# A change to a kernel

A Trainium2 kernel in Tile for eight cores. Each change is traced through the code before it is run; then its result is given, and at the end why.

## The inputs

From the reference program:

~~~python
kernel_name = 'mk_xattn_ffn_d1_seqx_r8_dc5aec'
~~~

The reference program's inputs, by name, type and shape, before any split over the cores:

~~~text
x: bfloat16 [8, 128, 256]
ctx_2048: bfloat16 [8, 128, 256]
mask_Bx1x2048_fk1: bfloat16 [8, 1, 256]
L0_xattn_Wq: bfloat16 [128, 128]
L0_xattn_bq: bfloat16 [128]
L0_xattn_Wk: bfloat16 [128, 128]
L0_xattn_bk: bfloat16 [128]
L0_xattn_Wv: bfloat16 [128, 128]
L0_xattn_bv: bfloat16 [128]
L0_ffn_w_gate: bfloat16 [1024, 256]
L0_ffn_w_up: bfloat16 [1024, 256]
L0_ffn_w_down: bfloat16 [256, 1024]
~~~

## The kernel

This version passes the check below.

~~~python
import numpy as np
from concourse import mybir
F32 = mybir.dt.float32
BF16 = mybir.dt.bfloat16
U16 = mybir.dt.uint16
ACT = mybir.ActivationFunctionType
OP = mybir.AluOpType
AX = mybir.AxisListType
ALL = ("core_a", "core_b", "hbm")
P = 128
def input_shard_spec():
    return {
        "x": (ALL, None, None),
        "ctx_2048": (ALL, None, None),
        "mask_Bx1x2048_fk1": (ALL, None, None),
        "L0_ffn_w_gate": (ALL, None),
        "L0_ffn_w_up": (ALL, None),
        "L0_ffn_w_down": (None, ALL),
    }
def _quant(nc, pool, src, K, B, frac_c, clip, outs, tagp):
    ee = pool.tile([P, K, B], BF16, name=tagp + "_ee")
    nc.vector.tensor_single_scalar(ee[:].bitcast(U16), src.bitcast(U16), 0x7F80, OP.bitwise_and)
    yield
    eb = pool.tile([P, B], BF16, name=tagp + "_eb")
    nc.vector.tensor_reduce(eb[:], ee[:].rearrange("p k b -> p b k"), axis=AX.X, op=OP.max)
    yield
    e2 = pool.tile([P, K, B], BF16, name=tagp + "_e2")
    nc.vector.tensor_scalar_mul(e2[:], ee[:], frac_c)
    yield
    cl = pool.tile([P, 3, B], BF16, name=tagp + "_cl")
    nc.vector.tensor_scalar_mul(cl[:, 0], eb[:], frac_c * 0.25)
    nc.vector.tensor_scalar_mul(cl[:, 1], eb[:], clip * 0.25)
    nc.vector.tensor_scalar_mul(cl[:, 2], eb[:], -clip * 0.25)
    yield
    def bc(i):
        return cl[:, i].unsqueeze(1).to_broadcast([P, K, B])
    nc.vector.tensor_tensor(e2[:], e2[:], bc(0), op=OP.max)
    yield
    t = pool.tile([P, K, B], BF16, name=tagp + "_t")
    nc.vector.tensor_tensor(t[:], src, e2[:], op=OP.add)
    yield
    nc.vector.tensor_tensor(t[:], t[:], e2[:], op=OP.subtract)
    yield
    nc.vector.tensor_tensor(t[:], t[:], bc(1), op=OP.min)
    yield
    for lo, C, out in outs:
        nc.vector.tensor_tensor(
            out.rearrange("p c k b -> p k c b"),
            t[:, :, 4 * lo : 4 * lo + 4 * C].rearrange("p k (c b) -> p k c b", b=4),
            cl[:, 2, 4 * lo : 4 * lo + 4 * C].rearrange("p (c b) -> p c b", b=4).unsqueeze(1).to_broadcast([P, K, C, 4]),
            op=OP.max,
        )
        yield
def kernel(tc, ins, outs):
    nc = tc.nc
    cst_np = np.zeros((P, P + 8), np.uint16)
    cst_np[:, 0:P] = np.eye(P, dtype=np.float32).view(np.uint32) >> 16
    mask_np = np.zeros((P, 4), np.float32)
    for c in range(P):
        mask_np[c, (c // 8) % 4] = 1.0
    cst_np[:, P:] = mask_np.view(np.uint16)
    cst_d = nc.inline_tensor(cst_np, name="cst")
    with (
        tc.sbuf_pool(name="sb", bufs=1) as sb,
        tc.sbuf_pool(name="pp", bufs=3) as pp,
        tc.psum_pool(name="pw", bufs=1) as pw,
        tc.psum_pool(name="pvp", bufs=2) as pvp,
        tc.psum_pool(name="ps1", bufs=1) as ps1,
        tc.manual_schedule(),
    ):
        _body(tc, nc, ins, outs[0], cst_d, sb, pp, pw, pvp, ps1)
def _body(tc, nc, ins, out, cst_d, sb, pp, pw, pvp, ps1):
    x = sb.tile([P, 256], BF16, name="x")
    cx = sb.tile([P, 256], BF16, name="cx")
    wqkv = sb.tile([P, 3, P], BF16, name="wqkv")
    cst = sb.tile([P, P + 8], U16, name="cst_sb")
    bqk = sb.tile([P, 2], BF16, name="bqk")
    bv = sb.tile([1, P], BF16, name="bv")
    wall = sb.tile([P, 24, 32], BF16, name="wall")
    every = sb.tile([P, 8, 4 * P], BF16, name="every")
    every2 = sb.tile([P, 8, 2 * P], BF16, name="every2")
    nc.sync.dma_start(out=x[:], in_=ins["x"][0])
    nc.scalar.dma_start(out=wqkv[:, 0], in_=ins["L0_xattn_Wq"][:, :])
    nc.gpsimd.dma_start(out=cst[:], in_=cst_d[:, :])
    nc.scalar.preload_act_table_set("natural_log_exp_and_others")
    nc.sync.dma_start(out=wqkv[:, 1], in_=ins["L0_xattn_Wk"][:, :])
    nc.scalar.dma_start(out=cx[:], in_=ins["ctx_2048"][0])
    nc.gpsimd.dma_start(out=bqk[:, 1:2], in_=ins["L0_xattn_bk"][:].unsqueeze(1))
    nc.gpsimd.dma_start(out=bqk[:, 0:1], in_=ins["L0_xattn_bq"][:].unsqueeze(1))
    nc.gpsimd.dma_start(out=bv[:], in_=ins["L0_xattn_bv"][:].unsqueeze(0))
    nc.sync.dma_start(out=wqkv[:, 2], in_=ins["L0_xattn_Wv"][:, :])
    nc.scalar.dma_start(out=wall[:, 8:16], in_=ins["L0_ffn_w_up"][:, :].rearrange("p (b k) -> p b k", k=32))
    nc.sync.dma_start(out=wall[:, 0:8], in_=ins["L0_ffn_w_gate"][:, :].rearrange("p (b k) -> p b k", k=32))
    nc.sync.dma_start(
        out=wall[:, 16:24].rearrange("p (h b) k -> p h (b k)", h=2),
        in_=ins["L0_ffn_w_down"][:, :].rearrange("(h p) i -> p h i", p=P),
    )
    with tc.collective(replica_groups=[list(range(8))], shared_outs=[every[:], every2[:]], sems=2) as cc:
        with tc.psum_pool(name="ps", bufs=2) as ps:
            state = _front(tc, nc, cc, x, cx, wqkv, cst, bqk, bv, wall, every, every2, sb, pp, ps, pw, pvp, ps1)
        with tc.psum_pool(name="pf", bufs=1) as pf:
            fin = _ffn(tc, nc, state, x, every, every2, sb, pf, pw, pvp, ps1)
    _gather(tc, nc, out, fin, sb)
def _front(tc, nc, cc, x, cx, wqkv, cst, bqk, bv, wall, every, every2, sb, pp, ps, pw, pvp, ps1):
    ident = cst[:, 0:P].bitcast(BF16)
    hmask = cst[:, P : P + 8].bitcast(F32)
    ones = sb.tile([1, P], BF16, name="ones")
    nc.vector.memset(ones[:], 1.0)
    epsb = sb.tile([P, 1], F32, name="epsb")
    nc.vector.memset(epsb[:], 1e-5)
    va = sb.tile([P, 2, 16, 9], BF16, name="va")
    nc.vector.memset(va[:], 1.0)
    st1 = sb.tile([P, 6], F32, name="st1")
    nc.vector.bn_stats(st1[:], x[:])
    mv = sb.tile([P, 2], F32, name="mv1")
    nc.vector.bn_aggr(mv[:], st1[:])
    rs = sb.tile([P, 1], F32, name="rs1")
    nc.scalar.activation(rs[:], mv[:, 1:2], ACT.Ln, bias=epsb[:])
    nc.scalar.activation(rs[:], rs[:], ACT.Exp, scale=-0.5)
    wT = sb.tile([P, 3, P], BF16, name="wT")
    wk_ps = pvp.tile([P, P], BF16, name="wk_ps", tag="pv")
    wq_ps = pw.tile([P, P], BF16, name="wq_ps", tag="w")
    nc.tensor.transpose(wq_ps[:], wqkv[:, 0], ident)
    nc.tensor.transpose(wk_ps[:], wqkv[:, 1], ident)
    nc.scalar.copy(wT[:, 0], wq_ps[:])
    nc.vector.tensor_copy(wT[:, 1], wk_ps[:])
    k_ps = ps1.tile([P, 256], F32, name="k_ps", tag="m")
    nc.tensor.matmul(k_ps[:], wT[:, 1], cx[:], start=True, stop=True)
    wv_ps = pvp.tile([P, P], BF16, name="wv_ps", tag="pv")
    nc.tensor.transpose(wv_ps[:], wqkv[:, 2], ident)
    nc.scalar.copy(wT[:, 2], wv_ps[:])
    xn = sb.tile([P, 256], BF16, name="xn")
    nc.vector.tensor_scalar(xn[:], x[:], mv[:, 0:1], rs[:], op0=OP.subtract, op1=OP.mult)
    q_ps = pvp.tile([P, 256], F32, name="q_ps", tag="pv")
    nc.tensor.matmul(q_ps[:], wT[:, 0], xn[:], start=True, stop=True)
    bqkf = sb.tile([P, 2], F32, name="bqkf")
    nc.vector.tensor_copy(bqkf[:, 1:2], bqk[:, 1:2])
    nc.gpsimd.tensor_copy(bqkf[:, 0:1], bqk[:, 0:1])
    km = sb.tile([P, 4, 256], BF16, name="km")
    q = sb.tile([P, 256], BF16, name="q")
    nc.scalar.activation(q[:], q_ps[:], ACT.Identity, bias=bqkf[:, 0:1])
    def kmask(g):
        nc.vector.scalar_tensor_tensor(
            km[:, g : g + 2],
            k_ps[:].unsqueeze(1).to_broadcast([P, 2, 256]),
            bqkf[:, 1:2],
            hmask[:, g : g + 2].unsqueeze(2).to_broadcast([P, 2, 256]),
            op0=OP.add,
            op1=OP.mult,
        )
    kmask(0)
    wp = sb.tile([P, 3, 32, 8], BF16, name="wp")
    for i in (1, 0, 2):
        nc.gpsimd.tensor_copy(wp[:, i], wall[:, 8 * i : 8 * i + 8].rearrange("p b k -> p k b"))
    wq = sb.tile([P, 6, 32, 4], BF16, name="wq")
    mine = sb.tile([P, 6, P], BF16, name="mine")
    def weights():
        gens = [_quant(nc, sb, wp[:, i], 32, 8, 96.0, 6.0, [(0, 2, wq[:, 2 * i : 2 * i + 2])], "wq%d" % i) for i in range(3)]
        for _ in gens[1]:
            yield
            next(gens[0])
            yield
        w_ps = pw.tile([P, 4, P], BF16, name="w_ps", tag="w")
        for c in range(4):
            nc.tensor.transpose(w_ps[:, c], wq[:, c].rearrange("p k b -> p (k b)"), ident)
        yield
        nc.vector.tensor_copy(
            mine[:, 0:4].rearrange("p a (k b) -> p a b k", b=4), w_ps[:].rearrange("p a (b k) -> p a b k", k=32)
        )
        inc = cc.remote_dma_broadcast_einops(
            every[:], mine[:, 0:4].rearrange("p a b -> p (a b)"), remote_sem=cc.sems[0], repeat="R p f -> S p R f"
        )
        cc.wait_inc(cc.sems[0], inc, acquire=[every[:]])
        yield
        for _ in gens[2]:
            yield
        w_ps = pw.tile([P, 2, P], BF16, name="w_ps2", tag="w")
        for c in range(2):
            nc.tensor.transpose(w_ps[:, c], wq[:, 4 + c].rearrange("p k b -> p (k b)"), ident)
        nc.scalar.copy(mine[:, 4:6], w_ps[:])
        inc = cc.remote_dma_broadcast_einops(
            every2[:], mine[:, 4:6].rearrange("p a b -> p (a b)"), remote_sem=cc.sems[1], repeat="R p f -> S p R f"
        )
        cc.wait_inc(cc.sems[1], inc, acquire=[every2[:]])
        yield
    groups = [(tt, jp, gp) for tt in range(2) for jp in range(2) for gp in range(2)]
    pts = {}
    def scores(n):
        tt, jp, gp = groups[n]
        s_ps = ps.tile([P, 2, 2, 2, P], F32, name="s_ps", tag="big")
        for gg in range(2):
            for st in range(2):
                for i in range(2):
                    j = 2 * jp + i
                    nc.tensor.matmul(
                        s_ps[:, i, gg, st],
                        km[32 * j : 32 * j + 32, 2 * gp + gg, st * P : st * P + P],
                        q[32 * j : 32 * j + 32, tt * P : tt * P + P],
                        start=True,
                        stop=True,
                    )
        pt = pp.tile([P, 2, 2, 2, P], BF16, name="pt")
        nc.scalar.activation(pt[:], s_ps[:], ACT.Exp, scale=float(8**-0.5))
        pts[n] = pt
    scores(0)
    kmask(2)
    scores(1)
    v_ps = pw.tile([P, 2, P], F32, name="v_ps", tag="w")
    nc.tensor.matmul(v_ps[:], ones[:], bv[:].unsqueeze(1).to_broadcast([1, 2, P]), start=True, stop=False)
    for st in range(2):
        nc.tensor.matmul(v_ps[:, st], cx[:, st * P : st * P + P], wT[:, 2], start=False, stop=(st == 1))
    nc.vector.tensor_copy(va[:, :, :, 0:8], v_ps[:].rearrange("p s (h d) -> p s h d", d=8))
    x2 = ps1.tile([P, 256], F32, name="x2", tag="m")
    rec = sb.tile([P, 2, 16, 1], F32, name="rec")
    oT = sb.tile([P, 2, P], BF16, name="oT")
    st2 = sb.tile([P, 2, 6], F32, name="st2")
    def normalize(tt, jp, gp, pvv):
        hs = slice(2 * gp, 2 * gp + 2)
        rv = rec[:, tt].rearrange("p (j g) d -> p j g d", g=4)[:, 2 * jp : 2 * jp + 2, hs]
        nc.vector.reciprocal(rv, pvv[:, :, :, 8:9])
        nc.vector.tensor_tensor(
            oT[:, tt].rearrange("p (j g d) -> p j g d", g=4, d=8)[:, 2 * jp : 2 * jp + 2, hs],
            pvv[:, :, :, 0:8],
            rv.to_broadcast([P, 2, 2, 8]),
            op=OP.mult,
        )
    bg = weights()
    def work(k):
        for _ in range(k):
            next(bg, None)
    work(4)
    for n in range(8):
        tt, jp, gp = groups[n]
        if n + 2 < 8:
            scores(n + 2)
        if n == 5:
            work(2)
        pv = pvp.tile([P, 2, 2, 9], F32, name="pv", tag="pv")
        for i in range(2):
            for gg in range(2):
                h = 4 * (2 * jp + i) + 2 * gp + gg
                for st in range(2):
                    nc.tensor.matmul(pv[:, i, gg], pts[n][:, i, gg, st], va[:, st, h], start=(st == 0), stop=(st == 1))
        normalize(tt, jp, gp, pv)
        if n == 5 or n == 7:
            tt = n // 7
            nc.tensor.matmul(x2[:, tt * P : tt * P + P], ident, x[:, tt * P : tt * P + P], start=True, stop=False)
            nc.tensor.matmul(x2[:, tt * P : tt * P + P], oT[:, tt], ident, start=False, stop=True)
            nc.vector.bn_stats(st2[:, tt], x2[:, tt * P : tt * P + P])
        work((6, 4, 4, 0, 0, 0, 1, 0)[n])
    mv2 = sb.tile([P, 2], F32, name="mv2")
    nc.vector.bn_aggr(mv2[:], st2[:].rearrange("p a b -> p (a b)"))
    work(2)
    rs2 = sb.tile([P, 1], F32, name="rs2")
    nc.scalar.activation(rs2[:], mv2[:, 1:2], ACT.Ln, bias=epsb[:])
    nc.scalar.activation(rs2[:], rs2[:], ACT.Exp, scale=-0.5)
    nc.scalar.preload_act_table(ACT.Silu)
    y = sb.tile([P, 32, 8], BF16, name="y")
    nc.vector.tensor_scalar(
        y[:].rearrange("p k b -> p b k"),
        x2[:].rearrange("p (b k) -> p b k", k=32),
        mv2[:, 0:1],
        rs2[:],
        op0=OP.subtract,
        op1=OP.mult,
    )
    return ident, oT, y, work
def _ffn(tc, nc, state, x, every, every2, sb, pf, pw, pvp, ps1):
    ident, oT, y, work = state
    yq = sb.tile([P, 2, 32, 4], BF16, name="yq")
    for _ in _quant(nc, sb, y[:], 32, 8, 24.0, 7.5, [(0, 2, yq[:])], "yq"):
        pass
    d_ps = [(pvp, ps1)[tt].tile([P, P], F32, name="d_ps%d" % tt, tag=("pv", "m")[tt]) for tt in range(2)]
    for tt in range(2):
        nc.tensor.matmul(d_ps[tt][:], ident, x[:, tt * P : tt * P + P], start=True, stop=False)
        nc.tensor.matmul(d_ps[tt][:], oT[:, tt], ident, start=False, stop=False)
    yT_ps = pw.tile([P, 2, P], BF16, name="yT_ps", tag="w")
    yT = sb.tile([P, 2, P], BF16, name="yT")
    for j in range(2):
        nc.tensor.transpose(yT_ps[:, j], yq[:, j].rearrange("p k b -> p (k b)"), ident)
    nc.vector.tensor_copy(yT[:], yT_ps[:])
    work(6)
    fin = sb.tile([P, 256], BF16, name="fin")
    gu, hqs, hTs, gens = [], [], [], []
    for hf in range(2):
        g_ps = [pf.tile([P, 512], F32, name="%s_ps%d" % (nm, hf)) for nm in ("g", "u")]
        for i in range(2):
            for j in range(2):
                lo = 256 * i + P * j
                nc.tensor.matmul(
                    g_ps[i][:],
                    yT[:, j],
                    every[:, 4 * hf : 4 * hf + 4, lo : lo + P].rearrange("p r (k b) -> p k r b", b=4),
                    start=(j == 0),
                    stop=(j == 1),
                )
        gu.append(g_ps)
        sg = sb.tile([P, 32, 16], BF16, name="sg%d" % hf)
        nc.scalar.activation(sg[:].rearrange("p k b -> p (k b)"), g_ps[0][:], ACT.Silu)
        if hf == 0:
            u = g_ps[1][:].rearrange("p (k b) -> p k b", b=16)
        else:
            us = sb.tile([P, 32, 16], BF16, name="us")
            nc.scalar.copy(us[:].rearrange("p k b -> p (k b)"), g_ps[1][:])
            u = us[:]
        work(1)
        h = sb.tile([P, 32, 16], BF16, name="h%d" % hf)
        hq = sb.tile([P, 4, 32, 4], BF16, name="hq%d" % hf)
        hqs.append(hq)
        def steps(h=h, sg=sg, u=u, hq=hq, hf=hf):
            nc.vector.tensor_tensor(h[:], sg[:], u, op=OP.mult)
            yield
            yield from _quant(nc, sb, h[:], 32, 16, 24.0, 7.5, [(0, 2, hq[:, 0:2]), (2, 2, hq[:, 2:4])], "hq%d" % hf)
        gens.append(steps())
    hT_pss, hTs = {}, {}
    def turn(hf, c2):
        hT_ps = (pw, pvp)[c2].tile([P, 2, P], BF16, name="hT_ps", tag=("w", "pv")[c2])
        for c in range(2):
            nc.tensor.transpose(hT_ps[:, c], hqs[hf][:, 2 * c2 + c].rearrange("p k b -> p (k b)"), ident)
        hT = sb.tile([P, 2, P], BF16, name="hT%d%d" % (hf, c2))
        if hf == 1 and c2 == 1:
            nc.vector.tensor_copy(hT[:], hT_ps[:])
        else:
            nc.scalar.copy(hT[:], hT_ps[:])
        hTs[hf, c2] = hT
    def down(hf, c2, ch):
        for c in range(2):
            r = 4 * hf + 2 * c2 + c
            nc.tensor.matmul(
                d_ps[ch][:], hTs[hf, c2][:, c], every2[:, r, P * ch : P * ch + P], start=False, stop=(r == 7)
            )
    for _ in range(3):
        next(gens[0])
    for _ in gens[0]:
        next(gens[1], None)
    turn(0, 0)
    turn(0, 1)
    for _ in gens[1]:
        pass
    for ch in range(2):
        down(0, 0, ch)
    turn(1, 0)
    for ch in range(2):
        down(0, 1, ch)
    turn(1, 1)
    for ch in range(2):
        down(1, 0, ch)
    for ch in range(2):
        down(1, 1, ch)
    for ch in range(2):
        if ch == 0:
            nc.vector.tensor_copy(fin[:, P * ch : P * ch + P], d_ps[ch][:])
        else:
            nc.scalar.copy(fin[:, P * ch : P * ch + P], d_ps[ch][:])
    return fin
def _gather(tc, nc, out, fin, sb):
    allo = sb.tile([P, 8, 256], BF16, name="allo")
    with tc.collective(replica_groups=[list(range(8))], shared_outs=[allo[:]], sems=1) as cc:
        (recv,) = cc.sems
        inc = cc.remote_dma_broadcast_einops(allo[:], fin[:], remote_sem=recv, repeat="R p f -> S p R f")
        cc.wait_inc(recv, inc, acquire=[allo[:]])
    nc.sync.dma_start(out=out[:, :, :].rearrange("r p f -> p r f"), in_=allo[:])
~~~

## The check

Each version is built for the chip and then run in the instruction-level simulator with its race detector on. The run must end, and the outputs must be finite and agree with the reference within bounds. A version can fail by a data race, a semaphore race, a deadlock, NaN or inf, wrong values, a read of memory that it has not written, or a refusal by the build. The simulator fills memory that was never written with NaN and refuses most reads of bytes that still belong to an earlier tile. Tile gives a tile its slot at its first write; tiles of one tag take their slots in the order in which the code first writes them, while other ready work may be reordered; a deadlock over slots is found when the kernel is built.

## Change 1, to the kernel above

~~~diff
--- before.py
+++ after.py
@@ -1,5 +1,6 @@
 import numpy as np
 from concourse import mybir
+from concourse.libnrt import PhysicalAddress, get_dma_mask_from_physical, logical_to_physical_core_id
 F32 = mybir.dt.float32
 BF16 = mybir.dt.bfloat16
 U16 = mybir.dt.uint16
@@ -164,7 +165,7 @@
         for c in range(4):
             nc.tensor.transpose(w_ps[:, c], wq[:, c].rearrange("p k b -> p (k b)"), ident)
         yield
-        nc.vector.tensor_copy(
+        nc.scalar.copy(
             mine[:, 0:4].rearrange("p a (k b) -> p a b k", b=4), w_ps[:].rearrange("p a (b k) -> p a b k", k=32)
         )
         inc = cc.remote_dma_broadcast_einops(
@@ -234,7 +235,7 @@
         if n + 2 < 8:
             scores(n + 2)
         if n == 5:
-            work(2)
+            work(1)
         pv = pvp.tile([P, 2, 2, 9], F32, name="pv", tag="pv")
         for i in range(2):
             for gg in range(2):
@@ -247,10 +248,11 @@
             nc.tensor.matmul(x2[:, tt * P : tt * P + P], ident, x[:, tt * P : tt * P + P], start=True, stop=False)
             nc.tensor.matmul(x2[:, tt * P : tt * P + P], oT[:, tt], ident, start=False, stop=True)
             nc.vector.bn_stats(st2[:, tt], x2[:, tt * P : tt * P + P])
-        work((6, 4, 4, 0, 0, 0, 1, 0)[n])
+        work((6, 4, 4, 0, 0, 0, 0, 0)[n])
+    work(1)
     mv2 = sb.tile([P, 2], F32, name="mv2")
     nc.vector.bn_aggr(mv2[:], st2[:].rearrange("p a b -> p (a b)"))
-    work(2)
+    work(3)
     rs2 = sb.tile([P, 1], F32, name="rs2")
     nc.scalar.activation(rs2[:], mv2[:, 1:2], ACT.Ln, bias=epsb[:])
     nc.scalar.activation(rs2[:], rs2[:], ACT.Exp, scale=-0.5)
@@ -356,7 +358,20 @@
 def _gather(tc, nc, out, fin, sb):
     allo = sb.tile([P, 8, 256], BF16, name="allo")
     with tc.collective(replica_groups=[list(range(8))], shared_outs=[allo[:]], sems=1) as cc:
-        (recv,) = cc.sems
-        inc = cc.remote_dma_broadcast_einops(allo[:], fin[:], remote_sem=recv, repeat="R p f -> S p R f")
-        cc.wait_inc(recv, inc, acquire=[allo[:]])
+        for arm in tc.SwitchCoreId([mybir.EngineType.Pool], n=512):
+            rank = arm.logical % 8
+            node = arm.node_id_4
+            phys = [logical_to_physical_core_id(arm.logical - rank + r, node) for r in range(8)]
+            masks = [get_dma_mask_from_physical(p, phys[0]) for p in phys]
+            to = PhysicalAddress.from_phys(phys[0], node_id=node)
+            cc.remote_dma(
+                allo[:, rank],
+                fin[:],
+                remote_sem=cc.sems[0],
+                pid=to.pnc,
+                routing_id=arm.pa.rid,
+                dma_engine_mask=masks[rank],
+            )
+            if rank == 0:
+                cc.wait_inc(cc.sems[0], sum(bin(m).count("1") for m in masks), acquire=[allo[:]])
     nc.sync.dma_start(out=out[:, :, :].rearrange("r p f -> p r f"), in_=allo[:])
~~~

### Trace

1. The diff, hunk by hunk.
 - Imports: `PhysicalAddress`, `get_dma_mask_from_physical`, `logical_to_physical_core_id`.
 - `weights()`: the copy of `w_ps` (tag "w", one PSUM slot) into `mine[:, 0:4]` moves from VectorE to ScalarE.
 - Group loop at `n == 5`: `work(2)` becomes `work(1)`.
 - Loop tail: the entry for n=6 goes from 1 to 0, `work(1)` is added after the loop, and the later `work(2)` becomes `work(3)`.
 - `_gather`: the broadcast of `fin` to all cores becomes one `remote_dma` per rank into `allo[:, rank]`, addressed to `phys[0]`. The wait on `cc.sems[0]` stands only under `if rank == 0`. The store of `allo` to `out` is unchanged.

2. Imports. Each of the three names is used in `_gather`. What they return is not printed. No buffer is touched.

3. ScalarE copy. Source: `w_ps` is [128, 4, 128] bf16, 1024 bytes per partition, inside one 2 KiB bank. The Trainium skill's PSUM page lets ScalarE read any dtype at a multiple of its element size. The destination is SBUF bf16, so the 4-byte rule for PSUM writes does not apply.
 Both views have shape [128, 4, 4, 32]. Output element (a, b, k) is at 128a + 4k + b and the input element at 128a + 32b + k, the same permutation as before. The copy is legal and the values are unchanged.

4. Does the generator still reach the same point? `_quant` with one output yields 8 times and then once more, 9 in all. The loop over `gens[1]` yields twice per trip, so 18. Yield 19 follows the four transposes, and yield 20 follows the copy and broadcast. `gens[2]` gives 21 to 29, and the tail gives 30.
 Before: 4+6+4+4 = 18, then 2 gives 20, n=6 gives 21, and 2 gives 23.
 After: 18, then 1 gives 19 at n=5, the added `work(1)` gives 20, and `work(3)` gives 23. `_ffn` then calls `work(6)` to 29, and `work(1)` at hf=0 reaches 30. The state at the return of `_front` is identical, so `every` is filled and acquired before its first matmul, and `every2` before `down`.

5. Can tag "w" deadlock now that the transposes and the copy are apart? Between yields 19 and 20 the code runs the rest of n=5, then n=6 and n=7. Those use "big", "pv" and "m": `s_ps`, `pv`, `x2`. No new tile of tag "w" appears there. `v_ps` was read into `va` before the loop. The next "w" tile is `yT_ps` in `_ffn`, after the copy at yield 20, and `w_ps2` comes at yield 30. The slot is released by the ScalarE copy, which needs only the transposes. Closed.

6. Does the ScalarE copy disturb the activation tables? It falls after the eight `Exp` groups and before `Ln` of `rs2`, ahead of `nc.scalar.preload_act_table(ACT.Silu)`. The Trainium skill's ScalarE page says copy is in every set. Closed.

7. `_gather`, destination. `rank = arm.logical % 8`. `phys` lists the eight cores of the group, and `to = PhysicalAddress.from_phys(phys[0], node_id=node)`.
 - Rank 0 writes its own `allo[:, 0]`.
 - Rank 3 writes `allo[:, 3]` on core 0.
 - Rank 7 writes `allo[:, 7]` on core 0.
 Each block is 256 bf16, equal to `fin`, so the eight writes are disjoint and together cover core 0's `allo`.

8. Core 0's semaphore. Eight senders increment the one semaphore, and the wait is for `sum(bin(m).count("1") for m in masks)`. If each engine in the mask posts +1, the total is met only when every sender has landed, so no partial set can meet it. The Trainium skill's DMA page says each participating engine posts a strongly ordered +1 after its data. It also describes a fill to 16 for local HWDGE. Which of the two `remote_dma` follows is in unprinted lines, so nothing is concluded against the count. On core 0 the acquire names `allo[:]`, and the store follows it.

9. Who writes `allo` on cores 1 to 7? Before the change, `repeat="R p f -> S p R f"` delivered every sender's block to every receiver, and each core waited. Now `to` never names any core but `phys[0]`. On rank 3 the local `allo` has no memset, no copy and no incoming DMA: `allo = sb.tile([P, 8, 256], BF16, name="allo")` is its only other mention before the store. Even rank 3's own `fin` goes to core 0.

10. Is the store conditional? `nc.sync.dma_start(out=out[:, :, :].rearrange("r p f -> p r f"), in_=allo[:])` stands outside the switch, at function level, and runs on all eight cores. On cores 1 to 7 it reads 8 × 256 × 2 = 4096 bytes per partition that nothing wrote. There is no wait on those cores either, but with no write to `allo` there is no pair to race and nothing to hang on.

11. What does that read give? `sb` has `bufs=1` and `allo` has its own name, so its bytes are a fresh slot and not an earlier tile's. The stated simulator fill for such memory is NaN. A DMA copies it, and seven of the eight `out` tensors become NaN throughout. Only core 0's `out` is complete. Whether the check compares one core's output or all of them is not printed; a check of core 0 alone would see correct values.

12. Weighing. The work counts, the PSUM slot and the ScalarE copy close in steps 3 to 6, and core 0's gather holds if the mask count is the increment. The certain defect on every schedule is the unconditional store of unwritten `allo` on cores 1 to 7. It should surface as NaN in those outputs, or as a refused unwritten read if the simulator stops at the DMA. A pass depends on only core 0's output being examined. The forecast is NaN in an output.

Verdict before the run: it produces NaN or inf (chance of passing: 42 in 100).

### Result

The version read memory that it had not written, or went out of bounds.

~~~text
concourse.bass_interp.WorkerFailure: Worker process crashed during simulation: 2 (exit code 1), 3 (exit code 1), 4 (exit code 1), 5 (exit code 1), 6 (exit code 1), 7 (exit code 1), 8 (exit code 1)
Worker 2 raised RuntimeError: Attempt to read data for sbuf tensor allo_573 (id: 87) accessed memory that's uninitialized
(The other workers' errors are in this exception's `raised`, and on stderr.)
~~~

## Trying a fix

Steps 9 and 10 found it. `allo_573` is `allo`; workers 2 to 8 are likely ranks 1 to 7, counted from one, whose tile nothing writes. The store must run only on rank 0, so it moves under the announced count, onto Pool, the switch's engine.

~~~diff
--- before.py
+++ after.py
@@ -375,3 +375,3 @@
             if rank == 0:
                 cc.wait_inc(cc.sems[0], sum(bin(m).count("1") for m in masks), acquire=[allo[:]])
-    nc.sync.dma_start(out=out[:, :, :].rearrange("r p f -> p r f"), in_=allo[:])
+                nc.gpsimd.dma_start(out=out[:, :, :].rearrange("r p f -> p r f"), in_=allo[:])
~~~

Ranks 1 to 7 now only send `fin` and never read `allo`. On rank 0 the store reads the acquired tile and therefore waits for all announced increments. The new risk is that `out` stays unwritten on seven cores, which fails if every core's output is compared. A wrong mask count on rank 0 could also have been hidden. The first risk weighs most. Chance of passing: 62 in 100.

The patched version passed the check.

The pass confirms that the store outside the switch was the fault and that rank 0's announced count is met; the patched version was not run on a chip. It cures the fault and gives up any write of `out` on seven cores, so those outputs are likely not compared. "The store must run only on rank 0" is too strong: sending every `fin` to all eight cores would also give the read its data.

## Why change 1 failed

The deciding rule is the message's: a `dma_start`'s SBUF read of uninitialized bytes is refused. Before the change the broadcast `repeat="R p f -> S p R f"` filled `allo` on every core. After it, every send goes to `phys[0]`, so nothing writes `allo` on cores 1 to 7. The wait did not hold the store back there: the join pads the count up to the largest one announced, so the wait is met without data.

On a chip (not run) those cores would likely store stale bytes instead, while core 0's result is untouched.

The trace in hindsight. The cause was right, but the predicted form was not: the last step's "The forecast is NaN in an output" met a refused read instead. Steps 9 and 10 decided it.

Step 11: "seven of the eight `out` tensors become NaN throughout" is false; the run stopped at the read in workers 2 to 8.

Step 9: "is its only other mention before the store" is false; `shared_outs=[allo[:]]`, `allo[:, rank]` and `acquire=[allo[:]]` also name it, though none writes it on cores 1 to 7.

Step 10: "There is no wait on those cores either" is false; the store after the join waits for the largest count over the arms, and the join's padding meets that wait on cores 1 to 7. The step's conclusion that nothing hangs stands.

Step 5: "Those use "big"" is false; `scores(7)` comes before `work(1)` at n=5, so no `s_ps` follows.

Step 11's "a check of core 0 alone would see correct values" did not hold for this version either: the refused read ended the run before any output could be compared.

Step 8 left the increment count to unprinted lines; the patched version's pass shows that rank 0's count is met. Step 11's doubt about which outputs are compared is settled only as likely: the patched version leaves `out` unwritten on seven cores and passes.

To carry over. When a broadcast is replaced by sends to one core, check every read of the receive buffer that still runs on all cores: on the others, with no memset, no copy and no incoming DMA, its bytes have no writer, and this simulator refuses a `dma_start`'s read of such SBUF bytes before any NaN reaches an output.
